# Two layers of masked graph attention using gathered neighbour rows

A Trainium2 kernel in raw Bass, and a series of changes to it. Each change is traced through the code, then its result is given.

The kernel is written per engine, with each instruction queue ordered against the others by named semaphores. PE packs the adjacency matrix into PSUM words in four quarters, and DVE takes the largest words, derives row numbers for two direct neighbours per query and lists the remaining edges as overflow. Pool writes the constants, then issues the indirect gathers of neighbour rows into `xd` and `xo`, spaced by `rest` memsets. For each of two layers, PE, ACT and DVE work through eight pairs of tiles: queries, scores, exponents, weighted sums, the residual and a normalisation, with layer 1 gathering from `x1_dram`. If the overflow list does not fit, `too_many` opens a dense path.

## The inputs

The reference program's inputs, by name, type and shape:

~~~text
x: float32 [2048, 256]
adj: bool [2048, 2048]
L0_gnn_Wq: float32 [256, 256]
L0_gnn_Wk: float32 [256, 256]
L0_gnn_Wv: float32 [256, 256]
L1_gnn_Wq: float32 [256, 256]
L1_gnn_Wk: float32 [256, 256]
L1_gnn_Wv: float32 [256, 256]
~~~

## The kernel

This version passes the check below. Parts that the changes do not touch are left out, as marked.

~~~python
import concourse.bass as bass
from concourse import mybir
from contextlib import ExitStack
F32 = mybir.dt.float32
BF16 = mybir.dt.bfloat16
F16 = mybir.dt.float16
FP8 = mybir.dt.float8e4
U32 = mybir.dt.uint32
I32 = mybir.dt.int32
ALU = mybir.AluOpType
ACT = mybir.ActivationFunctionType
AX = mybir.AxisListType.X
P = 128
N = 2048
D = 256
T = N // P
H = D // P
LAYERS = 2
EPS = 1e-5
BANK = 512
TRUE_AS_FP8 = 2.0 ** -9
NO_EDGE = -(2.0 ** 100)
G = 16
NW = N // G
WT = P // G
QUARTERS = 4
QT = T // QUARTERS
HALVES = 2
HT = T // HALVES
S = 2
KG = 8
KW = S * KG
KO = 8
SLOTS = S + KO
NOBODY = -NO_EDGE / 2
CODES = 2 * KW - S
CODE0 = 127 + 7
LR = KO + 1
PAIRS = T // 2
SETUP = 4
LIST_AT = (0, 64)
CONSTS = 14
LONG = 512
FIRST_PAIRS = 3
FIRST_ROWS = 2 * P * FIRST_PAIRS
AHEAD = 10
EARLY_PAIRS = 2
SHORT = 320
def edges_and_dense(nc, x, adj, wq, wk, wv, out):
    ctx = ExitStack()
    with ctx:
        def sb(name, shape, dt=F32):
            return ctx.enter_context(nc.sbuf_tensor(name, shape, dt))
        def sem(name):
            return ctx.enter_context(nc.semaphore(name))
        x1_dram = nc.dram_tensor("x1_rows", (N, D), F32, kind="Internal").ap()
        X0 = sb("X0", [P, T, D])
        X1 = sb("X1", [P, T, D])
        X = [X0, X1, X0]
        adj_words = sb("adj_words", [P, T, N // 4], U32)
        W = sb("W", [P, LAYERS, 3, H, D])
        M = sb("M", [P, LAYERS, H, D])
        WvT = sb("WvT", [P, LAYERS, H, D])
        ident = sb("ident", [P, P])
        ones = sb("ones", [P, P])
        before = sb("before", [P, P], F16)
        ident_h = sb("ident_h", [P, P], F16)
        ones_h = sb("ones_h", [P, P], F16)
        iota_q = sb("iota_q", [P, P])
        iota_k = sb("iota_k", [P, KO])
        edge = sb("edge", [P, 1])
        iota_w = sb("iota_w", [1, QT, NW], BF16)
        one_h = sb("one_h", [1, P], BF16)
        row = sb("row", [P, 1], I32)
        row_lo = sb("row_lo", [P, 1], I32)
        row_exp = sb("row_exp", [P, 1], I32)
        row_pow = sb("row_pow", [P, 1], I32)
        group = sb("group", [P, WT])
        pack = sb("pack", [P, WT], BF16)
        top = sb("top", [P, T, KW])
        d_u, d_w, d_e = (sb(n, [P, HT, S], U32) for n in "d_u d_w d_e".split())
        d_code = sb("d_code", [P, HT, S])
        d_row = sb("d_row", [P, T, S], U32)
        d_none = sb("d_none", [P, T, S])
        third = sb("third", [P, T, KW])
        nbr = sb("nbr", [P, T, KO])
        n_over = sb("n_over", [P, T], F16)
        half = sb("half", [P, T])
        start_half = sb("start_half", [P, T])
        shift = sb("shift", [P, T])
        count = sb("count", [P, HALVES])
        per_query = sb("per_query", [P, T, LR], F16)
        own = sb("own", [P, T, P])
        own_h = sb("own_h", [P, T, P], F16)
        own_t = sb("own_t", [P, T, P])
# ... lines 96 to 105 left out
        Q = sb("Q", [P, T, D])
# ... lines 107 to 111 left out
        def lent(first, width, dt=F32):
            home = list_room if dt == F32 else list_room.bitcast(dt)
            return home[:, first * HT:(first + width) * HT].rearrange("p (t k) -> p t k", t=HT)
        present = lent(0, CODES)
        codes = lent(CODES, CODES)
        word_u, word_w, first_e, second_e = (lent(2 * CODES + i * KW, KW, U32) for i in range(4))
        first_p, rest, second_p, code1, code2 = (lent(2 * CODES + i * KW, KW) for i in range(4, 9))
        prod = sb("prod", [P, 2 * (S + 1), D])
        dist = sb("dist", [P, HT, P])
# ... lines 121 to 152 left out
        PS = ctx.enter_context(nc.psum_tensor("PS", [P, 8, BANK], F32))
        names = """w_first w_in x_first_in x_in x_rest_in memsets consts dc packed chained directs counted off_ps off_read shifts
            dist_ready own_ready own_copied own_t_ps own_t_sb l_ps listed over_ready flag m_ps m_sb xt_ps xt_sb q_ps q_sb
            rested qe_ready e_done s_done sk_in sk_ready masked topped me_ready totalled first_in both_in p_ready a_ready
# ... lines 157 to 167 left out
        def too_many(eng):
            eng.wait_ge(s["flag"], 1)
            return eng.If(eng.value_load(over_i[0:1, 0:1], min_val=0, max_val=P))
        def need(eng, name, value):
            if not isinstance(value, int) or value > 0:
                eng.wait_ge(s[name] if isinstance(name, str) else name, value)
        def tile(ap, t):
            return ap[:, bass.ds(t, 1), :].rearrange("p a d -> p (a d)")
        def halves(bank):
            return PS[:, bank, :].rearrange("p (j d) -> p j d", j=2)
        def packed_at(t):
            c, j = t // QT, t % QT
            return c % 2 * 2 + j // 2, (c // 2 * 2 + j % 2) * NW
        def words(t, g):
            w0, w1 = ((0, FIRST_ROWS // G), (FIRST_ROWS // G, NW))[g]
            bank, at_w = packed_at(t)
            return PS[:, bank, at_w + w0:at_w + w1]
        def grouped(ap):
            return ap.rearrange("p t (g k) -> p t g k", g=S)
        def among(k):
            return 0 <= k < PAIRS
        def expanded(n, j):
            return PS[:, n % 2, j * D:j * D + D]
        def edge_tops(n, p):
            return PS[:, (n + last_pair(p)) % 2, 0:2]
        def summed_at(j):
            return PS[:, 4, j * D:j * D + D]
        def list_bank(h):
            return 5 - 3 * h
        def own_t_bank(c):
            return (1, 3, 6, 7)[c]
        def parts(p):
            return ((0, 1), (1, 2)) if last_pair(p) else ((0, 2),)
        def last_pair(k):
            return k == PAIRS - 1
        def projected_into(j):
            return PS[:, 5 - 2 * j, 0:D]
        QUERIES_IN = ({1: 4, 2: 5, 4: 6, 5: 7}, {0: 11, 1: 12, 2: 13, 4: 14, 5: 15})
        LATE = range(PAIRS, PAIRS + 3)
        def queries_into(z):
            return 5 if z in LATE and z % 2 == 1 else 7
        def products_done(n, j):
            if n < PAIRS or n >= PAIRS + EARLY_PAIRS:
                return 2 * S * n + S * (j + 1)
            return 2 * S * PAIRS + 2 * EARLY_PAIRS + 2 * (n - PAIRS) + j + 1
        def roots_done(n, j=1):
            return n + n // PAIRS + 1 + (1 if last_pair(n % PAIRS) and j == 1 else 0)
        def offsets_done(n):
            return (PAIRS - 2) * (n // PAIRS) + min(n % PAIRS + 1, PAIRS - 2)
        def norms_done(layer, k):
            return (T - 4) * layer + 2 * (k + 1)
        def last_norms_done(layer, t):
            return 4 * layer + t - (T - 4) + 1
        @block.sync
        def _(sp):
            def adjacency(c):
                at_q = c * QT * P // 4
                for h in range(HALVES):
                    sp.dma_start(adj_words[:, HT * h:HT * h + HT, at_q:at_q + QT * P // 4],
                                 adj[HT * P * h:HT * P * (h + 1), at_q:at_q + QT * P // 4].rearrange(
                                     "(t p) n -> p t n", p=P)).then_inc(a_in[c][h], 16)
            def rows_in(t0, t1, name):
                sp.dma_start(X0[:, t0:t1, :], x[P * t0:P * t1, :].rearrange("(t p) d -> p t d", p=P)).then_inc(s[name], 16)
# ... lines 231 to 260 left out
        def _(pool):
            pool.memset(group[:, :], 1.0).then_inc(s["memsets"], 1)
            pool.iota(row[:, :], pattern=[[0, 1]], base=0, channel_multiplier=1).then_inc(s["consts"], 1)
            pool.memset(ident[:, :], 0.0).then_inc(s["memsets"], 1)
            pool.memset(before[:, :], 1.0).then_inc(s["memsets"], 1)
# ... lines 266 to 270 left out
            pool.affine_select(out=group[:, :], in_=group[:, :], compare_op=ALU.is_ge, fill=0.0, base=G - 1,
                               pattern=[[G, WT]], channel_multiplier=-1).then_inc(s["consts"], 1)
            pool.iota(iota_w[:, :, :], pattern=[[0, QT], [1, NW]], base=0, channel_multiplier=0,
                      allow_small_or_imprecise_dtypes=True).then_inc(s["consts"], 1)
            pool.memset(one_h[:, :], 1.0).then_inc(s["consts"], 1)
            pool.affine_select(out=ident[:, :], in_=ident[:, :], compare_op=ALU.not_equal, fill=1.0, base=0,
                               pattern=[[-1, P]], channel_multiplier=1).then_inc(s["consts"], 1)
            pool.affine_select(out=before[:, :], in_=before[:, :], compare_op=ALU.is_ge, fill=0.0, base=-1,
                               pattern=[[1, P]], channel_multiplier=-1).then_inc(s["consts"], 1)
            pool.memset(ones_h[:, :], 1.0).then_inc(s["consts"], 1)
            pool.affine_select(out=ident_h[:, :], in_=ident_h[:, :], compare_op=ALU.not_equal, fill=1.0, base=0,
                               pattern=[[-1, P]], channel_multiplier=1).then_inc(s["consts"], 1)
            pool.memset(ones[:, :], 1.0).then_inc(s["consts"], 1)
            pool.memset(eps[:, :], EPS).then_inc(s["consts"], 1)
            pool.memset(slots[:, :, :, SLOTS], NOBODY).then_inc(s["consts"], 1)
            pool.iota(iota_q[:, :], pattern=[[1, P]], base=0, channel_multiplier=0,
                      allow_small_or_imprecise_dtypes=True).then_inc(s["consts"], 1)
            pool.iota(iota_k[:, :], pattern=[[1, KO]], base=0, channel_multiplier=0,
                      allow_small_or_imprecise_dtypes=True).then_inc(s["consts"], 1)
            pool.iota(edge[:, :], pattern=[[0, 1]], base=0, channel_multiplier=1,
                      allow_small_or_imprecise_dtypes=True).then_inc(s["consts"], 1)
            rests = {"n": 0}
            def rest(width):
                need(pool, "rested", rests["n"])
                pool.memset(pause[:, 0:width], 0.0).then_inc(s["rested"], 1)
                rests["n"] += 1
            def direct_row(rows, t, k):
                pool.indirect_dma_start(xd[:, t, k, :], None, rows,
                                        bass.IndirectOffsetOnAxis(ap=d_row[:, t, k:k + 1], axis=0)).then_inc(d_in[t][k], 16)
            def overflow_row(rows, t):
                pool.indirect_dma_start(xo[:, t, :], None, rows,
                                        bass.IndirectOffsetOnAxis(ap=e_row[:, t:t + 1], axis=0)).then_inc(o_in[t], 16)
            def direct(rows, t, width=SHORT):
                for k in range(S):
                    direct_row(rows, t, k)
                    rest(width)
            def overflow(rows, t):
                overflow_row(rows, t)
                rest(SHORT)
            pool.wait_ge(s["directs"], 1)
            for t in range(3):
                direct(x, t, LONG)
            direct(x, 3)
            pool.wait_ge(s["directs"], 2)
            direct(x, 4)
            direct(x, 5)
            pool.wait_ge(s["listed"], 1)
            for t in range(6):
                overflow(x, t)
            for t in (6, 7):
                direct(x, t)
                overflow(x, t)
            pool.wait_ge(s["directs"], QUARTERS)
            for t in (HT, HT + 1):
                direct(x, t)
            pool.wait_ge(s["listed"], 2)
            for t in (HT, HT + 1):
                overflow(x, t)
            for t in range(HT + 2, T - 2):
                overflow(x, t)
                direct(x, t)
            for t in (T - 2, T - 1):
                overflow_row(x, t)
                for k in range(S):
                    direct_row(x, t, k)
            rest(LONG)
            pool.wait_ge(s["x1_first"], 16 * FIRST_PAIRS)
            for t in range(AHEAD):
                pool.wait_ge(s["first_in"], 2 * (t // 2 + 1))
                direct_row(x1_dram[0:FIRST_ROWS, :], t, 0)
                rest(SHORT)
            pool.wait_ge(s["x1_stored"], 16 * (PAIRS + 1 - FIRST_PAIRS))
            for k in range(PAIRS):
                paced = 0 < k < PAIRS - 1
                for t in (2 * k, 2 * k + 1):
                    overflow_row(x1_dram, t)
                    if paced:
                        rest(SHORT)
                for t in (2 * k, 2 * k + 1):
                    direct_row(x1_dram, t, 1)
                    if paced:
                        rest(SHORT)
                    if t >= AHEAD:
                        direct_row(x1_dram, t, 0)
                        if paced:
                            rest(SHORT)
            with too_many(pool):
                pool.memset(no_edge_ident[:, :], 0.0).then_inc(sa["no_edge_set"], 1)
                pool.wait_ge(sa["no_edge_set"], 1)
                pool.affine_select(out=no_edge_ident[:, :], in_=no_edge_ident[:, :], compare_op=ALU.not_equal,
                                   fill=NO_EDGE / TRUE_AS_FP8, base=0, pattern=[[-1, P]],
                                   channel_multiplier=1).then_inc(sa["no_edge"], 1)
                for layer in range(LAYERS):
                    if layer == 0:
                        pool.wait_ge(sa["x_again"], 16)
                    else:
                        pool.wait_ge(sa["normed"], layer * T)
                    with pool.Fori(0, T) as t:
                        pool.wait_ge(sa["xt_ps"], t + (layer * T + 1))
                        pool.tensor_copy(one_row[:, :], tile(X[layer], t)).then_inc(sa["staged"], 1)
                    with pool.Fori(0, T) as t:
                        pool.wait_ge(sa["res"], t + (layer * T + 2))
                        pool.tensor_copy(tile(X[layer + 1], t), new_row[:, :]).then_inc(sa["kept"], 1)
        @block.scalar
        def _(act):
            def weights(n, bank, into, nth):
                act.wait_ge(s["m_ps"], nth)
                act.activation(into[:, n, :, :], PS[:, bank, :].rearrange("p (h d) -> p h d", h=H), ACT.Copy).then_inc(s["m_sb"], 1)
            act.preload_act_table_set("natural_log_exp_and_others")
            def rows_turned(z):
                act.wait_ge(s["xt_ps"], z + 1)
                act.activation(xt[:, z % 2, :, :, :], PS[:, 6, :].rearrange("p (j h n) -> p j h n", j=2, h=H),
                               ACT.Copy).then_inc(s["xt_sb"], 1)
            def queries(z):
                k = z % PAIRS
                act.wait_ge(s["q_ps"], z + 1)
                if z >= PAIRS:
                    act.wait_ge(s["s_done"], 2 * S * (k + 1))
                act.activation(Q[:, 2 * k:2 * k + 2, :], halves(queries_into(z)), ACT.Copy).then_inc(s["q_sb"], 1)
            def distances(h):
                act.wait_ge(s["shifts"], h + 1)
                need(act, "own_ready", HT * h)
                for t in range(HT * h, HT * h + HT):
                    act.activation(dist[:, t % HT, :], iota_q[:, :], ACT.Abs, bias=shift[:, t:t + 1]).then_inc(s["dist_ready"], 1)
            def own_copied(h):
                act.wait_ge(s["own_ready"], HT * (h + 1))
                act.activation(own[:, HT * h:HT * h + HT, :], own_h[:, HT * h:HT * h + HT, :],
                               ACT.Copy).then_inc(s["own_copied"], 1)
            def own_turned(c):
                act.wait_ge(s["own_t_ps"], c + 1)
                act.activation(own_t[:, QT * c:QT * c + QT, :], PS[:, own_t_bank(c), :].rearrange("p (t q) -> p t q", t=QT),
                               ACT.Copy).then_inc(s["own_t_sb"], 1)
            weights(0, 4, M, 1)
            rows_turned(0)
            rows_turned(1)
            queries(0)
            distances(0)
            queries(1)
            own_copied(0)
            rows_turned(2)
            queries(2)
            own_turned(0)
            own_turned(1)
            rows_turned(3)
            distances(1)
            queries(3)
            weights(1, 4, M, 2)
            def exponents(layer, p, a, b):
                n = layer * PAIRS + p
                act.wait_ge(s["topped"], 2 * n + b)
                need(act, "both_in", 2 * (n - 1))
                for j in range(a, b):
                    t = 2 * p + j
                    act.activation(exps[:, n % 2, j, :], slots[:, n % 2, j, :], ACT.Exp, bias=neg_top[:, n % 2, j:j + 1],
                                   scale=-1.0, accum_out=total[:, t:t + 1]).then_inc(s["totalled"], 1)
            def first_rows(layer, p, a, b):
                n = layer * PAIRS + p
                act.wait_ge(s["totalled"], 2 * n + b)
                for j in range(a, b):
                    act.activation(first_row[:, n % 2, j, :], xd[:, 2 * p + j, 0, :], ACT.Copy,
                                   scale=exps[:, n % 2, j, 0:1]).then_inc(s["first_in"], 1)
            def overflow_weights(layer, p, a, b):
                n = layer * PAIRS + p
                act.wait_ge(s["me_ready"], 2 * n + b)
                for j in range(a, b):
                    act.activation(prob[:, n % 2, j:j + 1], edge_tops(n, p)[:, j:j + 1], ACT.Exp,
                                   bias=edge_score[:, n % 2, j:j + 1]).then_inc(s["p_ready"], 1)
                act.wait_ge(s["p_ready"], 2 * n + b)
                need(act, "y_ready", 2 * (n - 1))
                for j in range(a, b):
                    act.activation(weight[:, n % 2, j, :], own_t[:, 2 * p + j, :], ACT.Copy,
                                   scale=prob[:, n % 2, j:j + 1]).then_inc(s["a_ready"], 1)
            def summed(layer, p, a, b):
                n = layer * PAIRS + p
                act.wait_ge(s["y_ready"], 2 * n + b)
                need(act, "o_ready", 2 * (n - 1))
                if last_pair(p):
                    act.activation(y_sb[:, n % 2, a, :, :], summed_at(a).rearrange("p (h n) -> p h n", h=H),
                                   ACT.Copy).then_inc(s["y_sb_ready"], 1)
                else:
                    act.activation(y_sb[:, n % 2, :, :, :], PS[:, 4, :].rearrange("p (j h n) -> p j h n", j=2, h=H),
                                   ACT.Copy).then_inc(s["y_sb_ready"], 2)
            def roots(layer, p, a, b):
                n = layer * PAIRS + p
                act.wait_ge(s["spread"], 2 * n + b)
                if n >= 2:
                    act.wait_ge(s["rooted"], roots_done(n - 2))
                act.activation(log_var[:, n % 2, a:b], moment[:, n % 2, a:b, 1], ACT.Ln, bias=eps[:, 0:1]).then_inc(s["logged"], 1)
                act.wait_ge(s["logged"], roots_done(n, b - 1))
# ... lines 460 to 464 left out
            def normal(layer, p):
                n = layer * PAIRS + p
                act.wait_ge(s["scaled"], offsets_done(n))
                for j in range(2):
                    xn = X[layer + 1][:, 2 * p + j, :]
                    act.activation(xn, xn, ACT.Identity, bias=off_mean[:, n % 2, j:j + 1],
                                   scale=root[:, n % 2, j:j + 1]).then_inc(s["normed"], 1)
            for layer in range(LAYERS):
                for p in range(PAIRS):
# ... lines 474 to 488 left out
                    if layer == 0 and p == 3:
                        own_turned(2)
                        own_turned(3)
                    if layer == 0 and p == 0:
                        weights(0, 5, WvT, 3)
# ... lines 494 to 523 left out
                        act.activation(one_qT[:, :, :], PS[:, 6, 0:D].rearrange("p (h n) -> p h n", h=H),
                                       ACT.Copy).then_inc(sa["q_sb"], 1)
                        act.wait_ge(sa["neg_topped"], t + (layer * T + 1))
                        act.activation(all_prob, PS[:, 0:4, :].rearrange("p b n -> p (b n)"), ACT.Exp,
                                       bias=row_neg_top[:, :], accum_out=row_total[:, :]).then_inc(sa["exped"], 1)
                        for c in (1, 3):
                            act.wait_ge(sa["t_ps"], t * 4 + (layer * T * 4 + c + 1))
                            act.activation(all_probT[:, 4 * c:4 * c + 4, :],
                                           PS[:, 5, :].rearrange("p (k n) -> p k n", k=4), ACT.Copy).then_inc(sa["t_act"], 1)
                        act.wait_ge(sa["y_ps"], t + (layer * T + 1))
                        act.activation(y_sb[:, 0, 0, :, :], PS[:, 7, 0:D].rearrange("p (h n) -> p h n", h=H),
                                       ACT.Copy).then_inc(sa["y_sb"], 1)
                    act.wait_ge(sa["var_ready"], layer + 1)
                    act.activation(std[:, :], var_eps[:, :], ACT.Sqrt).then_inc(sa["std_ready"], 1)
        @block.vector
        def _(dve):
            chains = {"c": 0, "inv": {}}
            def chain(op):
                op.then_inc(s["chained"], 1)
                chains["c"] += 1
                return chains["c"]
            def chained(nth=None):
                dve.wait_ge(s["chained"], nth or chains["c"])
            def moments(s, layer):
                dve.tensor_tensor(mean2[:, :], bn[:, :, 1], bn[:, :, 4], ALU.add).then_inc(s["ln"], 1)
                dve.tensor_tensor(gap[:, :], bn[:, :, 1], bn[:, :, 4], ALU.subtract).then_inc(s["ln"], 1)
                dve.tensor_tensor(m2[:, :], bn[:, :, 2], bn[:, :, 5], ALU.add).then_inc(s["ln"], 1)
                dve.wait_ge(s["ln"], 6 * layer + 3)
                dve.tensor_scalar(mean[:, :], mean2[:, :], 0.5, None, ALU.mult).then_inc(s["ln"], 1)
                dve.scalar_tensor_tensor(out=gap2[:, :], in0=gap[:, :], scalar=0.25, in1=gap[:, :],
                                         op0=ALU.mult, op1=ALU.mult).then_inc(s["ln"], 1)
                dve.tensor_scalar(m2e[:, :], m2[:, :], 1.0 / D, EPS, ALU.mult, ALU.add).then_inc(s["ln"], 1)
                dve.wait_ge(s["ln"], 6 * layer + 6)
                dve.tensor_tensor(var_eps[:, :], m2e[:, :], gap2[:, :], ALU.add).then_inc(s["var_ready"], 1)
                dve.wait_ge(s["std_ready"], layer + 1)
                dve.reciprocal(rstd[:, :], std[:, :]).then_inc(s["rstd_ready"], 1)
                dve.wait_ge(s["rstd_ready"], layer + 1)
            dve.memset(started[:, 0:1], 0.0).then_inc(s["res"], 1)
            dve.wait_ge(s["consts"], 2)
            chain(dve.tensor_scalar(row_lo[:, :], row[:, :], G - 1, None, ALU.bitwise_and))
            chained()
            chain(dve.tensor_scalar(row_exp[:, :], row_lo[:, :], 127 + 9 + 7, None, ALU.add))
            chained()
            chain(dve.tensor_scalar(row_pow[:, :], row_exp[:, :], 23, None, ALU.logical_shift_left))
            chained()
            dve.tensor_scalar(pack[:, :], group[:, :], row_pow[:, :].bitcast(F32), None, ALU.mult).then_inc(s["dc"], 1)
            def largest_words(c):
                for t in range(QT * c, QT * c + QT):
                    dve.wait_ge(s["packed"], t // 2 + 1)
                    for g in range(S):
                        chain(dve.max(top[:, t, KG * g:KG * g + KG], words(t, g)))
            def direct_rows(c, upto):
                tiles = slice(QT * c, QT * upto)
                n = QT * (upto - c)
                largest = grouped(top[:, tiles, :])[:, :, :, 0]
                chained()
                chain(dve.tensor_copy(d_u[:, 0:n, :], largest))
                chained()
                chain(dve.tensor_scalar(d_w[:, 0:n, :], d_u[:, 0:n, :], NW - 1, None, ALU.bitwise_and))
                chain(dve.tensor_scalar(d_e[:, 0:n, :], largest.bitcast(U32), 23, None, ALU.logical_shift_right))
                chained()
                chain(dve.scalar_tensor_tensor(out=d_code[:, 0:n, :], in0=d_w[:, 0:n, :], scalar=float(G), in1=d_e[:, 0:n, :],
                                               op0=ALU.mult, op1=ALU.add))
                chained()
                dve.tensor_scalar(d_row[:, tiles, :], d_code[:, 0:n, :], float(CODE0), 0.0, ALU.subtract,
                                  ALU.max).then_inc(s["directs"], upto - c)
                chain(dve.tensor_scalar(d_none[:, tiles, :], largest, float(NW), -NO_EDGE, ALU.is_lt, ALU.mult))
            def overflow_codes(h):
                tiles = slice(HT * h, HT * h + HT)
                chained()
                key = top[:, tiles, :]
                chain(dve.tensor_copy(word_u, key))
                chain(dve.tensor_scalar(first_e, key.bitcast(U32), 23, None, ALU.logical_shift_right))
                chain(dve.tensor_scalar(first_p.bitcast(U32), key.bitcast(U32), 0x7F800000, None, ALU.bitwise_and))
                chained()
                chain(dve.tensor_scalar(word_w, word_u, NW - 1, None, ALU.bitwise_and))
                chain(dve.tensor_tensor(rest, key, first_p, ALU.subtract))
                chained()
                chain(dve.scalar_tensor_tensor(out=code1, in0=word_w, scalar=float(G), in1=first_e, op0=ALU.mult, op1=ALU.add))
                chain(dve.tensor_scalar(second_e, rest.bitcast(U32), 23, None, ALU.logical_shift_right))
                chain(dve.tensor_scalar(second_p.bitcast(U32), rest.bitcast(U32), 0x7F800000, None, ALU.bitwise_and))
                chained()
                chain(dve.scalar_tensor_tensor(out=code2, in0=word_w, scalar=float(G), in1=second_e, op0=ALU.mult, op1=ALU.add))
                for g in range(S):
                    chain(dve.scalar_tensor_tensor(
                        out=codes[:, :, (KG - 1) * g:(KG - 1) * (g + 1)], in0=grouped(key)[:, :, g, 1:KG], scalar=float(NW),
                        in1=grouped(code1)[:, :, g, 1:KG], op0=ALU.is_ge, op1=ALU.mult))
                chain(dve.tensor_tensor(third[:, tiles, :], rest, second_p, ALU.subtract))
                chained()
                chain(dve.scalar_tensor_tensor(out=codes[:, :, KW - S:CODES], in0=rest, scalar=float(NW), in1=code2,
                                               op0=ALU.is_ge, op1=ALU.mult))
                chained()
                chain(dve.tensor_scalar(present, codes, 0.0, None, ALU.is_gt))
                chained()
                with nc.allow_low_precision(reason="a sum of at most 30 ones is a whole number that float16 holds"):
                    dve.reduce_sum(n_over[:, tiles], present, axis=AX).then_inc(s["counted"], 1)
# ... lines 620 to 622 left out
            def query_lists(h):
                tiles = slice(HT * h, HT * h + HT)
                for t in range(HT):
                    chain(dve.max(nbr[:, HT * h + t, :], codes[:, t, :]))
                chained()
                chain(dve.tensor_scalar(per_query[:, tiles, 0:KO], nbr[:, tiles, :], float(CODE0), None, ALU.subtract))
                chain(dve.tensor_scalar(no_slot[:, tiles, :], nbr[:, tiles, :], 0.0, -NO_EDGE, ALU.is_equal, ALU.mult))
# ... lines 630 to 639 left out
            def ownership(h):
                tiles = slice(HT * h, HT * h + HT)
                dve.wait_ge(s["dist_ready"], HT * (h + 1))
                dve.tensor_tensor(own_h[:, tiles, :], dist[:, :, :], half[:, tiles, None].to_broadcast([P, HT, P]),
                                  ALU.is_lt).then_inc(s["own_ready"], HT)
            def what_edges_get(h):
# ... lines 646 to 658 left out
                dve.tensor_scalar(e_row[:, tiles], code_e[:, :], 0.0, None, ALU.max).then_inc(s["listed"], 1)
            dve.wait_ge(s["consts"], CONSTS)
            largest_words(0)
            direct_rows(0, 1)
# ... lines 663 to 710 left out
            def edge_scores(layer, p, a, b):
                n = layer * PAIRS + p
                dve.wait_ge(s["e_done"], 2 * n + b)
                dve.scalar_tensor_tensor(
                    out=score_k[:, n % 2, a:b, :], in0=k_hot[:, 2 * p + a:2 * p + b, :], scalar=-1.0,
                    in1=edge_score[:, n % 2, a:b, None].to_broadcast([P, b - a, KO]), op0=ALU.mult,
                    op1=ALU.mult).then_inc(s["sk_in"], b - a)
# ... lines 718 to 724 left out
            def tops(layer, p, a, b):
                n = layer * PAIRS + p
                dve.wait_ge(s["masked"], 2 * n + b)
                dve.wait_ge(s["s_done"], products_done(n, b - 1))
                dve.tensor_reduce(out=neg_top[:, n % 2, a:b], in_=slots[:, n % 2, a:b, :], axis=AX,
                                  op=ALU.min).then_inc(s["topped"], b - a)
            def both(layer, p, j):
                n = layer * PAIRS + p
                need(dve, "y_ready", 2 * (n - 1))
                dve.wait_ge(s["first_in"], 2 * n + j + 1)
                dve.scalar_tensor_tensor(out=both_rows[:, n % 2, j, :], in0=xd[:, 2 * p + j, 1, :], scalar=exps[:, n % 2, j, 1:2],
                                         in1=first_row[:, n % 2, j, :], op0=ALU.mult, op1=ALU.add).then_inc(s["both_in"], 1)
            def inverses(layer, p, a, b):
                n = layer * PAIRS + p
                dve.wait_ge(s["totalled"], 2 * n + b)
                last = chain(dve.reciprocal(inv[:, 2 * p + a:2 * p + b], total[:, 2 * p + a:2 * p + b]))
                for j in range(a, b):
                    chains["inv"][2 * n + j] = last
            def residual(layer, p, j):
                n = layer * PAIRS + p
                t = 2 * p + j
                dve.wait_ge(s["o_ready"], 2 * n + j + 1)
                chained(chains["inv"][2 * n + j])
                dve.scalar_tensor_tensor(out=X[layer + 1][:, t, :], in0=projected_into(j), scalar=inv[:, t:t + 1],
                                         in1=X[layer][:, t, :], op0=ALU.mult, op1=ALU.add).then_inc(s["res"], 1)
            def row_stats(layer, p, j):
                n = layer * PAIRS + p
                dve.wait_ge(s["res"], 2 * n + j + 2)
                dve.bn_stats(bn_pair[:, n % 2, j, :], X[layer + 1][:, 2 * p + j, :]).then_inc(s["stats"], 1)
# ... lines 754 to 769 left out
            def late_norm(layer, k, j):
                n = layer * PAIRS + k
                xn = X[layer + 1][:, 2 * k + j, :]
                dve.wait_ge(s["rooted"], roots_done(n, j))
                dve.tensor_scalar(xn, xn, moment[:, n % 2, j, 0:1], root[:, n % 2, j:j + 1], ALU.subtract,
                                  ALU.mult).then_inc(s["normed_last"], 1)
# ... lines 776 to 886 left out
        def _(pe):
            def product(n, bank):
                for h in range(H):
                    for e in range(H):
                        last = nc.tensor.matmul(PS[:, bank, h * D:h * D + D], W[:, n, 0, e, h * P:h * P + P], W[:, n, 1, e, :],
                                                start=(e == 0), stop=(e == H - 1))
                last.then_inc(s["m_ps"], 1)
            def turned(n, bank):
                for h in range(H):
                    for e in range(H):
                        last = nc.tensor.transpose(PS[:, bank, h * D + e * P:h * D + e * P + P],
                                                   W[:, n, 2, e, h * P:h * P + P], ident[:, :])
                last.then_inc(s["m_ps"], 1)
            def word_places(c):
                nc.tensor.matmul(PS[:, c, :], one_h[:, :], iota_w[:, :, :].rearrange("o t w -> o (t w)"), start=True, stop=False,
                                 skip_group_check=True)
            def pack_part(c):
                need(pe, "directs", c - 1)
                for h in range(HALVES):
                    pe.wait_ge(a_in[c][h], 16)
                    for t in range(QT * c, QT * c + QT):
                        bank, at_w = packed_at(t)
                        for i in range(HT * h, HT * h + HT):
                            last = nc.tensor.matmul(PS[:, bank, at_w + i * WT:at_w + (i + 1) * WT],
                                                    adj_words[:, i, t * (P // 4):(t + 1) * (P // 4)].bitcast(FP8), pack[:, :],
                                                    start=False, stop=True, skip_group_check=True)
                        if h == HALVES - 1 and t % 2 == 1:
                            last.then_inc(s["packed"], 1)
            def transposes(z):
                need(pe, "xt_sb", z)
# ... lines 917 to 921 left out
                    if k < PAIRS - 2:
                        pe.wait_ge(s["normed"], norms_done(0, k))
                    else:
                        pe.wait_ge(s["normed_last"], last_norms_done(0, 2 * k + 1))
                for j in range(2):
                    for h in range(H):
                        at_h = j * D + h * P
                        last = nc.tensor.transpose(PS[:, 6, at_h:at_h + P], rows[:, 2 * k + j, h * P:h * P + P], ident[:, :])
                last.then_inc(s["xt_ps"], 1)
            def queries(z):
                pe.wait_ge(s["xt_sb"], z + 1)
                need(pe, "q_sb", z)
                if z == 6:
                    pe.wait_ge(s["own_t_sb"], 4)
                if z == LATE.start:
                    pe.wait_ge(s["m_sb"], 2)
                if queries_into(z) == 5:
                    pe.wait_ge(s["res"], 2 * PAIRS)
                for j in range(2):
                    for h in range(H):
                        last = nc.tensor.matmul(PS[:, queries_into(z), j * D:j * D + D], xt[:, z % 2, j, h, :], M[:, z // PAIRS, h, :],
                                                start=(h == 0), stop=(h == H - 1))
                last.then_inc(s["q_ps"], 1)
            def offsets(h):
                tiles = slice(HT * h, HT * h + HT)
                at_o = LIST_AT[h]
                pe.wait_ge(s["counted"], h + 1)
                nc.tensor.matmul(PS[:, list_bank(h), at_o:at_o + HT], before[:, :], n_over[:, tiles], start=True, stop=True)
                nc.tensor.matmul(PS[:, list_bank(h), at_o + HT:at_o + 2 * HT], ones_h[:, :], n_over[:, tiles], start=True,
                                 stop=True).then_inc(s["off_ps"], 1)
            def lists(h):
                pe.wait_ge(s["off_read"], h + 1)
                for t in range(HT * h, HT * h + HT):
                    at_l = LIST_AT[h] + 2 * HT + t % HT * LR
                    pe.wait_ge(s["own_ready"], t + 1)
                    last = nc.tensor.matmul(PS[:, list_bank(h), at_l:at_l + LR], own_h[:, t, :], per_query[:, t, :],
                                            start=True, stop=True)
                last.then_inc(s["l_ps"], 1)
            def own_turns(c):
                for t in range(QT * c, QT * c + QT):
                    at_q = t % QT * P
                    last = nc.tensor.matmul(PS[:, own_t_bank(c), at_q:at_q + P], own_h[:, t, :], ident_h[:, :], start=True,
                                            stop=True)
                last.then_inc(s["own_t_ps"], 1)
            def busy(count):
                for i in range(count):
                    nc.tensor.matmul(PS[:, 6, 0:P], ident_h[:, :], before[:, :], start=True, stop=True)
            pe.wait_ge(s["consts"], 4)
            for c in range(QUARTERS):
                word_places(c)
            pe.wait_ge(s["dc"], 1)
            pack_part(0)
            pe.wait_ge(s["consts"], CONSTS)
            busy(2)
            pack_part(1)
            pe.wait_ge(s["w_first"], 32)
            product(0, 4)
            pe.wait_ge(s["x_first_in"], 16)
            transposes(0)
            transposes(1)
            pe.wait_ge(s["m_sb"], 1)
            queries(0)
            offsets(0)
            pack_part(2)
            queries(1)
            pack_part(3)
            lists(0)
            pe.wait_ge(s["x_in"], 16)
            transposes(2)
            def expand(layer, p):
                n = layer * PAIRS + p
                if layer == 0 and 2 * p % HT == 0:
                    pe.wait_ge(s["own_copied"], 2 * p // HT + 1)
                pe.wait_ge(s["q_sb"], n + 1)
                need(pe, "p_ready", 2 * n if p == 0 else 2 * (n - 1))
                for j in range(2):
                    last = nc.tensor.matmul(expanded(n, j), own[:, 2 * p + j, :], Q[:, 2 * p + j, :], start=True, stop=True)
                last.then_inc(s["qe_ready"], 1)
            def scatter(layer, p, a, b):
                n = layer * PAIRS + p
                need(pe, "masked", 2 * n + a)
                if layer == 0 and p == 0:
                    pe.wait_ge(s["off_read"], 2)
                if layer == 0 and p == 2:
                    pe.wait_ge(s["listed"], 2)
                if layer == 0 and p == 4:
                    pe.wait_ge(s["own_t_sb"], 3)
                if layer == 0 and p == 6:
                    pe.wait_ge(s["own_t_sb"], 4)
                if layer == 1 and p == 5:
                    pe.wait_ge(s["over_ready"], 1)
                    nc.tensor.matmul(PS[:, 2, 2 * KO:2 * KO + 1], ones[:, :], over2[:, :], start=True, stop=True)
                pe.wait_ge(s["sk_in"], 2 * n + b)
                for j in range(a, b):
                    last = nc.tensor.matmul(PS[:, 2, j * KO:(j + 1) * KO], own_t[:, 2 * p + j, :], score_k[:, n % 2, j, :],
                                            start=True, stop=True)
                last.then_inc(s["sk_ready"], b - a)
            def tops_of_edges(layer, p, a, b):
                n = layer * PAIRS + p
                pe.wait_ge(s["topped"], 2 * n + b)
# ... lines 1022 to 1168 left out
def kernel(**inputs):
# ... lines 1170 to 1174 left out
    for name, value in inputs.items():
# ... lines 1176 to 1179 left out
        ap[name] = nc.dram_tensor(f"in_{name}", a.shape, mybir.dt.from_np(a.dtype), kind="ExternalInput").ap()
    out = nc.dram_tensor("out", (N, D), F32, kind="ExternalOutput").ap()
# ... lines 1182 to 1185 left out
~~~

## The check

Each version is built for the chip and then run in the instruction-level simulator with its race detector on. The run must end, and the outputs must be finite and agree with the reference within bounds. A version can fail by a data race (a PSUM bank conflict among them), a semaphore race, a deadlock, NaN or inf, wrong values, a read of memory that it has not written, or a refusal by the build. The simulator fills memory that was never written with NaN and refuses most reads of bytes that still belong to an earlier tile.

## Change 1, to the kernel above

~~~diff
--- before.py
+++ after.py
@@ -966,12 +966,11 @@
             def busy(count):
                 for i in range(count):
                     nc.tensor.matmul(PS[:, 6, 0:P], ident_h[:, :], before[:, :], start=True, stop=True)
-            pe.wait_ge(s["consts"], 4)
+            pe.wait_ge(s["consts"], CONSTS)
             for c in range(QUARTERS):
                 word_places(c)
             pe.wait_ge(s["dc"], 1)
             pack_part(0)
-            pe.wait_ge(s["consts"], CONSTS)
             busy(2)
             pack_part(1)
             pe.wait_ge(s["w_first"], 32)
~~~

The change makes the PE stream wait for the full `CONSTS` count on `consts` before `word_places`, and removes the later wait that stood before `busy(2)`. Two things are to be checked: whether every increment that brings `consts` to `CONSTS` is issued without needing anything PE produces, and whether the reads of `ident_h` and `before` in `busy(2)` are ordered after the Pool writes of those buffers.

The printed Pool lines raise `consts` fourteen times, from the iota of `row` to the iota of `edge`, and `CONSTS` is 14. All of them stand ahead of `pool.wait_ge(s["directs"], 1)`. What follows `pack_part(0)` on PE already stood behind a wait for 14. Behind its new wait PE now also has `word_places` and `pack_part(0)`, the second of which raises `packed`. Its first reader is `largest_words(0)` on DVE, and that call stands behind `dve.wait_ge(s["consts"], CONSTS)`, so it already needs all fourteen. `dc` follows `dve.wait_ge(s["consts"], 2)` and a chain of DVE's own steps. The count therefore reaches 14 while PE stands still.

`busy(2)` reads `ident_h` and `before`. Their `affine_select` instructions make the eighth and the sixth printed increment, each attached to the writing instruction. The Trainium skill's GPSIMD page states that such an instruction completes once its writes have landed for all eight cores. The wait for 14 covers both, and it stands in PE's stream ahead of `word_places`, hence ahead of `busy(2)`. The reads stay ordered after both writes.

Verdict: it passes the check.

Result: the version passed the check.

## Change 2, to the kernel above

~~~diff
--- before.py
+++ after.py
@@ -352,8 +352,7 @@
                         rest(SHORT)
                     if t >= AHEAD:
                         direct_row(x1_dram, t, 0)
-                        if paced:
-                            rest(SHORT)
+                        rest(SHORT)
             with too_many(pool):
                 pool.memset(no_edge_ident[:, :], 0.0).then_inc(sa["no_edge_set"], 1)
                 pool.wait_ge(sa["no_edge_set"], 1)
@@ -408,8 +407,8 @@
             queries(1)
             own_copied(0)
             rows_turned(2)
+            own_turned(0)
             queries(2)
-            own_turned(0)
             own_turned(1)
             rows_turned(3)
             distances(1)
~~~

The change makes the `rest(SHORT)` after the late slot-0 `direct_row` unconditional, and moves `own_turned(0)` ahead of `queries(2)` on the scalar engine. Two things are to be checked: whether PE can raise `own_t_ps` to 1 without needing the `q_sb` increment of `queries(2)`, and whether every `rest` waits for a `rested` count that the memsets before it supply.

`own_turns(0)` multiplies `own_h` tiles 0 to 3, which PE's earlier `lists(0)` has waited for through `pe.wait_ge(s["own_ready"], t + 1)`. On ACT, `own_turned(0)` and `own_turned(1)` stand before `rows_turned(3)`, the fourth `xt_sb` increment. PE's `queries(3)` waits for `q_sb` at 3 and also for `xt_sb` at 4; since the printed kernel ends, `own_turns(0)` precedes it on PE. `expand(0, 2)` waits for `q_sb` at 3 too, but also for `p_ready` at 2, raised in ACT's layer loop. Products of pair 2 fill `slots` half 0, which `exponents(0, 0)` reads in that loop, so they come later as well. `own_t_ps` reaches 1 with `q_sb` at 2.

With `AHEAD` 10, the late slot 0 gathers are tiles 10 to 15, and 10 to 13 were paced already. The new rests follow tiles 14 and 15. Before them 43 + 10 + 28 = 81 rests were issued, so they wait for 81 and 82. Each earlier memset raised `rested` once, so both counts are supplied by Pool itself.

Verdict: it passes the check.

Result: the version passed the check.

## Change 3, on top of change 1

~~~diff
--- before.py
+++ after.py
@@ -568,8 +568,8 @@
             chained()
             dve.tensor_scalar(pack[:, :], group[:, :], row_pow[:, :].bitcast(F32), None, ALU.mult).then_inc(s["dc"], 1)
             def largest_words(c):
+                dve.wait_ge(s["packed"], c + 1)
                 for t in range(QT * c, QT * c + QT):
-                    dve.wait_ge(s["packed"], t // 2 + 1)
                     for g in range(S):
                         chain(dve.max(top[:, t, KG * g:KG * g + KG], words(t, g)))
             def direct_rows(c, upto):
~~~

The change replaces the per-tile wait on `packed` in `largest_words` with one wait for `c + 1` before the tile loop. Two things are to be checked: whether `packed` at `c + 1` means that `pack_part(c)` has finished all `QT` tiles that `words` reads, and whether no PE write is in flight in a PSUM bank while `dve.max` reads it.

`pack_part(c)` runs `h` outside and `t` inside, and raises `packed` only where `h == HALVES - 1 and t % 2 == 1`. A quarter gives two increments: `packed` is 2c + 1 after its first two tiles and 2c + 2 after all four. The new wait asks for `c + 1`, which is 1 in quarter 0. At that count tiles 0 and 1 are finished, while tiles 2 and 3 each still have eight matmuls of the second half to come.

`packed_at` puts tiles 0 and 1 in bank 0 and tiles 2 and 3 in bank 1. After the first increment PE writes bank 1 on all 128 partitions. DVE has passed its only wait, so after the maxima from bank 0 it reads `words(2, 0)` from bank 1, and nothing orders the two. The Trainium skill's PSUM page states that a matmul write and a VectorE read in one bank and quadrant collide, whichever columns they touch. Those reads also lack an order behind their own data. In quarter 1 the count 2 comes wholly from quarter 0, but quarter 0 is met first: a data race.

Verdict: it fails with a data race.

Result: the version failed with a data race.

~~~text
PsumBankConflict: PSUM bank conflict (core 0): DVE READ(PS) and the earlier PE WRITE(PS) both use PSUM bank 1, partitions 0-31, and nothing orders them: the earlier instruction is PE instruction #68 and engine DVE is only synchronized with PE instructions through #52. Two engines may not access one 2048-byte PSUM bank within the same 32-partition quadrant at the same time, reads included and whether or not their bytes overlap (here partitions 0-127 on PE and 0-127 on DVE): the bank is one single-ported RAM per partition and the hardware does not arbitrate. On trn2 the NEFF runs to completion and NRT reports TRAINIUM_NC_ERROR_TYPE_PSUM_COLLISION (NRT_EXEC_COMPLETED_WITH_ERR, code 1004), a colliding read can return corrupted data and a colliding Activation or DVE write is mostly dropped; measured for every pairing of a PE write, an Activation read or write and a DVE read or write in one block, clean across quadrants and across banks. Order the two with a semaphore wait, or put them on different banks. (neuron-cc's scheduler fences such pairs, in a pass concourse does not run; Tile serializes the accesses to each PSUM bank.)
[cut]
~~~

## Change 4, on top of change 1

~~~diff
--- before.py
+++ after.py
@@ -569,7 +569,7 @@
             dve.tensor_scalar(pack[:, :], group[:, :], row_pow[:, :].bitcast(F32), None, ALU.mult).then_inc(s["dc"], 1)
             def largest_words(c):
                 for t in range(QT * c, QT * c + QT):
-                    dve.wait_ge(s["packed"], t // 2 + 1)
+                    dve.wait_ge(s["packed"], t + 1)
                     for g in range(S):
                         chain(dve.max(top[:, t, KG * g:KG * g + KG], words(t, g)))
             def direct_rows(c, upto):
~~~

The change makes `largest_words` wait for `packed` to reach `t + 1` instead of `t // 2 + 1` before it reads tile `t`. Two things are to be checked: whether the increments of `packed` in `pack_part` add up to every value waited for, and whether each such value can be reached before the `directs` count that `pack_part` itself waits for.

Each `pack_part(c)` raises `packed` twice, for the two odd tiles, so four quarters give 8 in all. The new waits ask for 1 to 16, so from tile 8 on the value cannot exist. Tiles 0 to 3 ask for 1 to 4, which `pack_part(0)` and `pack_part(1)` supply.

For `directs`, `need(pe, "directs", c - 1)` asks nothing of the first two quarters and 1 of `pack_part(2)`. `direct_rows(0, 1)` follows `largest_words(0)` and supplies that 1, so this wait is met.

The circle closes elsewhere, at tile 4. DVE waits there for `packed` at 5 while it stands at 4, and the fifth increment belongs to `pack_part(2)`. On PE, `offsets(0)` stands between `pack_part(1)` and `pack_part(2)` and holds `pe.wait_ge(s["counted"], h + 1)`, a wait for 1. `counted` is raised in `overflow_codes(0)`, after steps that begin by reading `top` for tiles 0 to 7. Tiles 4 to 7 of `top` are written by `largest_words(1)`, where DVE is standing. Neither engine can move: a deadlock, met before the impossible count of tile 8.

Verdict: it deadlocks.

Result: the version deadlocked.

~~~text
DeadlockException: Deadlock detected!
simulate(): machine quiescent with 33 timeline(s) still parked — deadlock:
  core 0 I-1378: parked on SemWait { wait: SyncWait { sync_type: semaphore, id: 108, ant_name: Some("packed"), wait_mode: sem_ge_imm, wait_value: Some(5), wait_reg: None }, receive_overhead_ns: 7 }
  core 0 I-1379: parked on DeviceAcquire { device: Engine { engine: DVE, component: WAIT_STAGE }, role: OTHER, parts: DeviceParts { mask: 65535, mode: 0 } }
  core 0 I-1381: parked on DeviceAcquire { device: Engine { engine: DVE, component: WAIT_STAGE }, role: OTHER, parts: DeviceParts { mask: 65535, mode: 0 } }
  core 0 I-1382: parked on DeviceAcquire { device: Engine { engine: DVE, component: WAIT_STAGE }, role: OTHER, parts: DeviceParts { mask: 65535, mode: 0 } }
[cut]
~~~

## Change 5, to the kernel above

~~~diff
--- before.py
+++ after.py
@@ -43,9 +43,9 @@
 LONG = 512
 FIRST_PAIRS = 3
 FIRST_ROWS = 2 * P * FIRST_PAIRS
-AHEAD = 10
+AHEAD = 12
 EARLY_PAIRS = 2
-SHORT = 320
+SHORT = 192
 def edges_and_dense(nc, x, adj, wq, wk, wv, out):
     ctx = ExitStack()
     with ctx:
@@ -408,8 +408,8 @@
             queries(1)
             own_copied(0)
             rows_turned(2)
+            own_turned(0)
             queries(2)
-            own_turned(0)
             own_turned(1)
             rows_turned(3)
             distances(1)
~~~

The change raises `AHEAD` to 12, lowers `SHORT` to 192, and moves `own_turned(0)` ahead of `queries(2)` on the scalar engine. Two things are to be checked: whether the `first_in` waits for the added tiles can be met and protect `xd` slot 0 until it has been read, and whether PE raises `own_t_ps` to 1 without needing the `q_sb` increment of `queries(2)`.

`first_rows` raises `first_in` once per tile after reading slot 0 of `xd`, so pairs 0 to 5 give 12. Pool asks `2 * (t // 2 + 1)`, which is 12 for tiles 10 and 11. The products came earlier, through `s_done`, `topped` and `totalled`. Every layer 0 gather stands before `rest(LONG)`, so pair 5 needs nothing behind the new waits. Slot 0 covers 48 words, rows below 768, which `x1_first` guards. `t >= AHEAD` now skips both tiles, leaving one layer 1 gather of slot 0 each. `SHORT` only narrows the `pause` memset.

PE's `lists(0)` has waited for `own_ready`, so `own_turns(0)` has its `own_h` tiles. `queries(3)`, which waits for `q_sb` at 3, also waits for `xt_sb` at 4, and ACT raises that in `rows_turned(3)`, behind `own_turned(0)`; as the printed kernel ends, `own_turns(0)` comes first on PE. `expand(0, 2)` additionally waits for `p_ready` from ACT's layer loop, and products of pair 2 reuse the `slots` half that `exponents(0, 0)` reads there. `own_t_ps` reaches 1 with `q_sb` at 2.

Verdict: it passes the check.

Result: the version passed the check.
